# A change to a kernel

A Trainium2 kernel in raw Bass. Each change is traced through the code before it is run; then its result is given, and at the end why.

## The kernel

This version passes the check below. Parts that the changes do not touch are left out, as marked.

~~~python
import itertools
from contextlib import ExitStack
import concourse.bass as bass
import numpy as np
from concourse import mybir
F32 = mybir.dt.float32
F32R = mybir.dt.float32r
BF16 = mybir.dt.bfloat16
ALU = mybir.AluOpType
ACT = mybir.ActivationFunctionType
AX = mybir.AxisListType
P = 128
HI, LO = 0, 1
PASSES = ((HI, HI), (HI, LO), (LO, HI))
D = 512
C = D // P
H = 16
HD = D // H
HG = P // HD
G = H // HG
F = 128
TB = 512
TT = TB // P
# ... lines 24 to 28 left out
FE = 256
UNITS = E + 2
# ... lines 31 to 36 stand in the diff
    return stage[:, n * C * D:(n + 1) * C * D].rearrange("p (c n) -> p c n", c=C)
def x3_slot(stage, n):
    first = UNIT + n % X3_SLOTS * X3_PART
    return stage[:, first:first + X3_PART]
# ... lines 41 to 43 left out
def constants():
    ident = np.eye(P, dtype=np.float32)
    quad = np.arange(P) // HD
    key = np.arange(P) % HD
# ... lines 48 to 67 left out
def decoder_kernel(nc, a, out):
    NB = a["x"].shape[0]
    BLK = a["x"].shape[1] // TB
    NBLK = NB * BLK
    x_blk = a["x"].rearrange("b (k t p) d -> (b k) p t d", t=TT, p=P)
    out_bat = out.rearrange("b (n p) d -> b p n d", p=P)
    x2_dram = nc.dram_tensor("x2_scratch", [NBLK, P, TT * D], F32).ap()
    q_dram = nc.dram_tensor("q_scratch", [NBLK, 2, HD, H * TB], F32).ap()
    x1_dram = nc.dram_tensor("x1_scratch", [NBLK, P, TT * D], F32).ap()
    xq_dram = nc.dram_tensor("xq_scratch", [NBLK, 2, P, C * TB], F32).ap()
    x3_dram = nc.dram_tensor("x3_scratch", [NBLK, P, C * TB], F32).ap()
    with ExitStack() as whole:
        ident = whole.enter_context(nc.sbuf_tensor("ident", [P, P], F32))
        half = whole.enter_context(nc.sbuf_tensor("half", [P, TT], F32))
        stage = whole.enter_context(nc.sbuf_tensor("stage", [P, 3 * C * D], F32))
        with ExitStack() as linear:
            kv_w = linear.enter_context(nc.sbuf_tensor("kv_w", [P, NB, H, HD], F32))
            ks_w = linear.enter_context(nc.sbuf_tensor("ks_w", [P, NB, H, HD], F32))
# ... lines 86 to 93 stand in the diff
    cols = slice(g * HG * TB, (g + 1) * HG * TB)
# ... lines 95 to 101 stand in the diff
    KP_SLOTS, KP_BANKS, BANKS = 6, 4, 3
    MM = C * len(PASSES)
    PARTS = 2
    K3_DMAS, Q_DMAS = 3 * HG, 2 * HG
# ... lines 106 to 122 left out
    def plan(i):
        units = [(key, n) for key in body_jobs(i) for n in range(length(key))]
        steps = []
        for g in range(G):
            part = units[len(units) * g // G:len(units) * (g + 1) // G]
            pieces = []
            for key, group in itertools.groupby(part, lambda unit: unit[0]):
                ns = [n for _, n in group]
                pieces.append((key, ns[0], ns[-1] + 1))
            steps.append(pieces)
# ... lines 133 to 145 stand in the diff
        n_act += key[1] in ("T", "Q", "K", "V")
        n_dve += key[1] != "V"
        ACT_AT[key], DVE_AT[key] = n_act, n_dve
    with ExitStack() as ctx:
        def sb(name, shape, dt=F32):
# ... lines 151 to 157 stand in the diff
        v = sb("v", [P, 2, TT, D])
        kp = sb("kp", [P, KP_SLOTS, HG * F])
# ... lines 160 to 167 left out
        pk = [ctx.enter_context(nc.psum_tensor(f"pr_pk{n}", [P, 512], F32)) for n in range(KP_BANKS)]
        p_kv = ctx.enter_context(nc.psum_tensor("pr_p_kv", [P, 512], F32))
        w_in, x_in = [sem(f"w_in{n}") for n in range(3)], sem("x_in")
        q_out, k3_in = [sem(f"q_out{n}") for n in range(PARTS)], [sem(f"k3_in{n}") for n in range(PARTS)]
        f_in, next_in, const_in, const_set = sem("f_in"), sem("next_in"), sem("const_in"), sem("const_set")
        zero_set = sem("zero_set")
        w_hi, w_lo, f_hi, f_lo = sem("w_hi"), sem("w_lo"), sem("f_hi"), sem("f_lo")
        filled, act_read, dve_read = sem("filled"), sem("act_read"), sem("dve_read")
        kp_full, relu_set, e_set, kp_set = sem("kp_full"), sem("relu_set"), sem("e_set"), sem("kp_set")
        stats_set, aggr_set, var_set = sem("stats_set"), sem("aggr_set"), sem("var_set")
        rstd_set, xn_set = sem("rstd_set"), sem("xn_set")
        kv_step, ks_step, kv_taken, sums_set = sem("kv_step"), sem("ks_step"), sem("kv_taken"), sem("sums_set")
# ... lines 180 to 187 stand in the diff
            def _(sp):
                def load_x(m):
                    if m:
                        sp.wait_ge(filled, POS[(m - 1, "T", TT - 1)] + 1)
                    sp.dma_start(x[:], x_blk[m]).then_inc(x_in, 16)
                def queries_out(m, part):
                    sp.wait_ge(dve_read, DVE_AT[(m, "Q", 2 * part + 1)])
                    groups = slice(2 * part, 2 * part + 2)
                    for s in (HI, LO):
                        for j in range(HG):
                            sp.dma_start(q_dram[m, s].rearrange("d (g j t) -> d g j t", g=G, j=HG)[:, groups, j],
                                         kq[j * HD:(j + 1) * HD, s, groups].bitcast(F32)).then_inc(q_out[part], 16)
                def keys_out(m, part):
                    sp.wait_ge(dve_read, DVE_AT[(m, "K", 2 * part + 1)])
                    if m:
                        sp.wait_ge(kp_full, STEPS * (m - 1) + TT * (2 * part + 2))
# ... lines 204 to 210 left out
                sp.dma_start(ident[:], a["ident"]).then_inc(const_in, 16)
                w_src = a["w_qkv"].rearrange("(c p) (n d) -> p c n d", p=P, n=3)
                for n in range(3):
                    sp.dma_start(staged(stage, n), w_src[:, :, n]).then_inc(w_in[n], 16)
                sp.dma_start(kp[0:3 * HD, 0:G].rearrange("p a f -> p (a f)"), a["features3"]).then_inc(f_in, 16)
                load_x(1)
                for i in range(-1, NBLK - 1):
# ... lines 218 to 222 left out
                    if i == 0:
                        sp.wait_ge(w_lo, 3)
                        sp.dma_start(staged(stage, 1), a["w_out"].rearrange("(c p) n -> p c n", p=P)).then_inc(next_in, 16)
# ... lines 226 to 237 stand in the diff
            @block.gpsimd
            def _(pool):
# ... lines 240 to 242 left out
                nc.gpsimd.memset(ks_w[:], 0.0).then_inc(zero_set, 1)
# ... lines 244 to 248 left out
                reciprocal_std(1)
                pool.wait_ge(zero_set, 1)
# ... lines 251 to 257 stand in the diff
                        nc.gpsimd.tensor_tensor(part, part, slot(step), ALU.add).then_inc(ks_step, 1)
                        if n == 2 * TT - 1 and i + 2 < NBLK:
                            reciprocal_std(i + 2)
            @block.scalar
# ... lines 262 to 268 stand in the diff
                    if kind == "T":
                        nc.scalar.copy(xt[:, HI, :, n * P:(n + 1) * P],
                                       bank_of(key)[:].rearrange("p (c n) -> p c n", c=C)).then_inc(act_read, 1)
                    elif kind == "V":
                        if m >= 2:
                            act.wait_ge(kv_step, STEPS * (m - 1))
                        nc.scalar.copy(v[:, m % 2, n], bank_of(key)[:]).then_inc(act_read, 1)
                    else:
                        if kind == "Q" and m:
                            act.wait_ge(k3_in[n // 2], 16 * K3_DMAS * k_before_q(m))
                        if kind == "K" and m < LAST:
                            act.wait_ge(q_out[n // 2], 16 * Q_DMAS * (m + 1))
                        elif kind == "K":
                            act.wait_ge(k3_in[n // 2], 16 * K3_DMAS * m)
                        nc.scalar.copy(kq[:, HI, n], bank_of(key)[:]).then_inc(act_read, 1)
                split_w(0)
                for t in range(TT):
                    take((0, "T", t))
                split_w(1)
# ... lines 288 to 307 stand in the diff
                        for key in jobs[:1]:
                            take(key)
                        for step in steps[2:]:
# ... lines 311 to 322 stand in the diff
                        dve.wait_ge(x_in, 16 * (m + 1))
                    nc.vector.bn_stats(stats[:, t], x[:, t]).then_inc(stats_set, 1)
                def variance(m):
# ... lines 326 to 330 left out
                    nc.vector.tensor_scalar(mv[:, :, 1], mv[:, :, 1], EPS, None, ALU.add).then_inc(var_set, 1)
# ... lines 332 to 335 left out
                def take(key):
                    kind, n = key[1:]
                    dve.wait_ge(act_read, ACT_AT[key])
                    if kind == "T":
                        part = slice(n * P, (n + 1) * P)
                        nc.vector.tensor_tensor(xt[:, LO, :, part], bank_of(key)[:].rearrange("p (c n) -> p c n", c=C),
                                                xt[:, HI, :, part].bitcast(F32), ALU.subtract).then_inc(dve_read, 1)
                    else:
                        nc.vector.tensor_tensor(kq[:, LO, n], bank_of(key)[:], kq[:, HI, n].bitcast(F32),
                                                ALU.subtract).then_inc(dve_read, 1)
                def take_kv(b):
                    dve.wait_ge(kv_step, STEPS * BLK * (b + 1))
                    if b:
                        dve.wait_ge(filled, POS[(b - 1, "KV")] + 1)
                    nc.vector.tensor_copy(kv_sum[:], p_kv[:]).then_inc(kv_taken, 1)
                def kv_out(b):
                    dve.wait_ge(filled, POS[(b, "KV")] + 1)
                    nc.vector.tensor_copy(kv_w[:, b].rearrange("p h d -> p (h d)"), bank_of((b, "KV"))[:])\
                        .then_inc(dve_read, 1)
                def ks_out(b):
                    if b == 0:
                        dve.wait_ge(zero_set, 2)
                    dve.wait_ge(filled, POS[(b, "KS")] + 1)
                    flat = ks_w[:, b].rearrange("p h d -> p (h d)")
                    for j in range(HG):
# ... lines 361 to 370 stand in the diff
                            kv_out(key[0])
                        elif key[1] == "KS":
                            ks_out(key[0])
                        elif key[1] != "V":
# ... lines 375 to 382 left out
                for t in range(TT):
                    take((0, "T", t))
                split_w(1)
                split_w(2)
                dve.wait_ge(f_hi, 1)
# ... lines 388 to 398 stand in the diff
                        take_all(first)
                        for step in steps[2:]:
                            feature(step)
# ... lines 402 to 404 left out
                                norm(i + 2, t)
                        if g == 1 and i + 2 < NBLK:
# ... lines 407 to 416 stand in the diff
                    n = POS[key] - BANKS
                    if n >= 0 and JOBS[n][1] == "V":
                        pe.wait_ge(act_read, ACT_AT[JOBS[n]])
                    elif n >= 0:
                        pe.wait_ge(dve_read, DVE_AT[JOBS[n]])
                def piece(key, lo, hi):
                    kind = key[1]
# ... lines 424 to 427 left out
                    for n in range(lo, hi):
# ... lines 429 to 433 left out
                        elif kind == "KS":
                            if n % HG == 0:
                                pe.wait_ge(ks_step, STEPS * (BLK * (key[0] + 1) - 1) + TT * (n // HG + 1))
                            mm = nc.tensor.matmul(out[:, 2 * n:2 * n + 2], ks_sum[:, key[0], n * F:(n + 1) * F], ones[:],
                                                  start=True, stop=True, skip_group_check=True)
                        else:
                            c, (s, m) = n // 3, PASSES[n % 3]
# ... lines 441 to 450 stand in the diff
                def ready(key):
                    m, kind = key[:2]
                    if kind == "T":
                        pe.wait_ge(xn_set, TT * m + key[2] + 1)
                    elif kind == "KV":
                        pe.wait_ge(kv_taken, m + 1)
                    elif kind != "KS":
                        if kind == ("Q" if m < LAST else "K") and key[2] == 0:
# ... lines 459 to 482 stand in the diff
                    if first and i:
                        pe.wait_ge(kv_taken, i // BLK)
                    for j in range(HG):
                        h = g * HG + j
                        mm = nc.tensor.matmul(p_kv[j * HD:(j + 1) * HD, g * F:(g + 1) * F],
                                              v[:, i % 2, t, h * HD:(h + 1) * HD], slot(step)[:, j * F:(j + 1) * F],
                                              start=first, stop=last, skip_group_check=True)
                    mm.then_inc(kv_step, 1)
                pe.wait_ge(const_in, 16)
# ... lines 492 to 516 stand in the diff
        1: [("XQ", 1, 0, 12)],
        2: [("R", 0), ("R", 1), ("R", 2), ("R", 3), ("XQ", 2, 0, 12)],
# ... lines 519 to 527 left out
    JOBS = []
# ... lines 529 to 534 left out
    POS = {key: n for n, key in enumerate(JOBS)}
    with ExitStack() as ctx:
        def sb(name, shape, dt=F32):
            return ctx.enter_context(nc.sbuf_tensor("li_" + name, shape, dt))
# ... lines 539 to 545 stand in the diff
        bq = sb("bq", [P, C])
        x = sb("x", [P, TT, D])
# ... lines 548 to 554 stand in the diff
        xq = sb("xq", [P, 2, 2, TB], F32R)
# ... lines 556 to 559 left out
        h_bank = [ctx.enter_context(nc.psum_tensor(f"li_h_bank{n}", [P, 512], F32)) for n in range(HBANKS)]
        bank = [ctx.enter_context(nc.psum_tensor(f"li_bank{n}", [P, 512], F32)) for n in range(BANKS)]
# ... lines 562 to 564 left out
        wo_hi, wo_lo, wq_hi, wq_lo = sem("wo_hi"), sem("wo_lo"), sem("wq_hi"), sem("wq_lo")
        x_in, x1_out = sem("x_in"), sem("x1_out")
        xq_out = [sem(f"xq_out{n}") for n in range(2)]
        h_full, bent_set, exp_set, qp_set = sem("h_full"), sem("bent_set"), sem("exp_set"), sem("qp_set")
# ... lines 569 to 571 left out
        num_full, num_taken = sem("num_full"), sem("num_taken")
# ... lines 573 to 578 left out
        TAKEN = {"XQ": xq_taken, "R": r_taken, "O": o_taken, "T": turn_lo}
# ... lines 580 to 596 stand in the diff
                    sp.dma_start(xq_dram[m].rearrange("s p n -> p s n")[:, :, g * TB:(g + 1) * TB],
                                 xq[:, g % 2].bitcast(F32)).then_inc(xq_out[g % 2], 16)
                sp.dma_start(spread_raw.rearrange("p g n -> p (g n)"), a["spread"]).then_inc(const_in, 16)
# ... lines 600 to 607 stand in the diff
                    if i >= 0 and i + 2 < NBLK and s in (2, 4, 6, 7):
                        load_q(i + 2, (2, 4, 6, 7).index(s))
                    if now and s == 6:
                        sp.wait_ge(o_taken, TT * (i + 1))
                        sp.dma_start(x1_dram[i], x[:].rearrange("p t d -> p (t d)")).then_inc(x1_out, 16)
                    if now and s == 7 and i + 1 < NBLK:
                        sp.wait_ge(x1_out, 16 * (i + 1))
                        sp.wait_ge(xn_set, TT * (i + 1))
                        sp.dma_start(x[:], x_blk[i + 1]).then_inc(x_in, 16)
                    if i == 0 and s == 7:
                        sp.wait_ge(wo_lo, 1)
                        sp.wait_ge(wq_lo, 1)
                        for n, name in enumerate(("WkT", "WvT", "WoT")):
                            sp.dma_start(staged(stage, n), a[name].rearrange("(c p) n -> p c n", p=P)).then_inc(next_in, 16)
# ... lines 622 to 627 left out
            def _(pool):
# ... lines 629 to 635 left out
                def reciprocal_low(i, n):
                    cols = slice(n * TB // 2, (n + 1) * TB // 2)
# ... lines 638 to 658 left out
            def _(act):
# ... lines 660 to 672 left out
                def reciprocal_high(i, n):
                    cols = slice(n * TB // 2, (n + 1) * TB // 2)
                    act.wait_ge(recip_set, 2 * i + n + 1)
                    nc.scalar.copy(rec[:, HI, cols], den[:, 1, cols]).then_inc(rec_hi, 1)
                def normalised(i, g):
# ... lines 678 to 680 left out
                    nc.scalar.copy(u_att[:, HI, g], num[:, g]).then_inc(norm_hi, 1)
                def turned(i, t):
# ... lines 683 to 685 left out
                    nc.scalar.copy(u_ln[:, HI, :, t * P:(t + 1) * P],
                                   bank_of(i, "T", t)[:].rearrange("p (c n) -> p c n", c=C)).then_inc(turn_hi, 1)
                def query(m, g):
# ... lines 689 to 692 left out
                    act.wait_ge(xq_full, G * m + g + 1)
# ... lines 694 to 722 stand in the diff
                            take_den(i)
# ... lines 724 to 732 left out
                    if now and s == 2:
                        for g in range(G):
# ... lines 735 to 748 stand in the diff
                        turned(i, 3)
                turns(slot)
            @block.vector
            def _(dve):
                def reciprocal(i, n):
                    cols = slice(n * TB // 2, (n + 1) * TB // 2)
                    dve.wait_ge(den_set, i + 1)
                    nc.vector.reciprocal(den[:, 1, cols], den[:, 0, cols]).then_inc(recip_set, 1)
# ... lines 757 to 760 left out
                def add_out(i, t):
# ... lines 762 to 771 left out
                    nc.vector.tensor_scalar(mv[:, t, 1:2], mv[:, t, 1:2], EPS, None, ALU.add).then_inc(aggr_set, 1)
# ... lines 773 to 779 left out
                def turned(i, t):
                    part = slice(t * P, (t + 1) * P)
# ... lines 782 to 797 stand in the diff
                def query(m, g):
                    dve.wait_ge(xq_hi, G * m + g + 1)
                    nc.vector.scalar_tensor_tensor(xq[:, g % 2, LO], bank_of(m, "XQ", g)[:], bq[:, g:g + 1],
                                                   xq[:, g % 2, HI].bitcast(F32), ALU.add, ALU.subtract)\
                        .then_inc(xq_taken, 1)
                def slot(i, s, ahead, now, behind):
                    first, second = [(lambda h=h: head(i + 1, h)) if ahead else (lambda: None)
# ... lines 805 to 808 left out
                    if s == 1 and now:
# ... lines 810 to 817 stand in the diff
                        normalise(i, 0)
                    first()
# ... lines 820 to 835 left out
                    if s == 2 and now:
# ... lines 837 to 843 stand in the diff
                    if i == 0 and s == 3:
                        dve.wait_ge(wq_hi, 1)
                        nc.vector.tensor_tensor(wq[:, LO], staged(stage, 2), wq[:, HI].bitcast(F32), ALU.subtract)\
# ... lines 847 to 855 left out
            def _(pe):
                def bank_free(key):
                    n = POS[key] - BANKS
                    if n >= 0:
# ... lines 860 to 866 stand in the diff
                        pe.wait_ge(qp_set, n - HBANKS + 1)
# ... lines 868 to 875 stand in the diff
                        mm = nc.tensor.matmul(p_den[j * HD:(j + 1) * HD, :], ks_w[:, b // BLK, HG * g + j], slot_of(j),
                                              start=(g == 0), stop=(g == G - 1), skip_group_check=True)
# ... lines 878 to 883 left out
                    mm.then_inc(num_full, 1)
# ... lines 885 to 925 left out
                def slot(i, s, ahead, now, behind):
                    for h in range(PER * s, PER * (s + 1) if ahead else 0):
                        head(i + 1, h)
                    for job in PLAN[s]:
                        m = block_of(i, job)
                        if m is None:
                            continue
                        {"XQ": queries, "ND": attend_group, "R": spread_out, "O": out_proj, "T": transposes}[job[0]](
                            m, *job[1:])
# ... lines 935 to 941 left out
def attend_cross(nc, a, NB, BLK, x1_dram, xq_dram, x2_dram, x3_dram, ident, half, stage):
    SU = HG + 1
    SLOTS = 2 * SU
    NBLK = NB * BLK
    QRING = 6
    K3 = 3 * HD
    ROWS = K3 + 1
# ... lines 949 to 952 left out
    ahead = lambda i, g: mx(i + 1, g) if i + 1 < NBLK else []
# ... lines 954 to 966 left out
    LAST_JOBS = [(NBLK - 1, kind, n) for kind in ("R", "O", "T") for n in range(G)]
    JOBS = [key for i in range(NBLK) for key in turn_jobs(i, 2, 5)] + LAST_JOBS
    VECTOR_JOBS = [key for i in range(NBLK) for key in turn_jobs(i, 3, MU) if key[1] not in ("T", "MT")] + LAST_JOBS[:-TT]
    POS = {key: n for n, key in enumerate(JOBS)}
    BANKS, SBANKS = 3, 2
# ... lines 972 to 974 left out
    with ExitStack() as ctx:
        def sb(name, shape, dt=F32):
            return ctx.enter_context(nc.sbuf_tensor("cr_" + name, shape, dt))
        def sem(name):
            return ctx.enter_context(nc.semaphore("cr_" + name))
        wo = sb("wo", [P, 2, C, D], F32R)
# ... lines 981 to 990 left out
        q3 = sb("q3", [ROWS, QRING, HG, TB], F32R)
# ... lines 992 to 1007 left out
        bank = [ctx.enter_context(nc.psum_tensor(f"cr_bank{n}", [P, 512], F32)) for n in range(BANKS)]
# ... lines 1009 to 1011 left out
        w_hi, w_lo, const_in, late_in, zero_set = sem("w_hi"), sem("w_lo"), sem("const_in"), sem("late_in"), sem("zero_set")
# ... lines 1013 to 1016 left out
        q_in = [sem(f"q_in{n}") for n in range(QRING)]
        filled, dve_read, act_read, s_full, s_read = (sem("filled"), sem("dve_read"), sem("act_read"), sem("s_full"),
                                                      sem("s_read"))
        heads_used, num_full, num_taken = sem("heads_used"), sem("num_full"), sem("num_taken")
# ... lines 1021 to 1041 left out
                def load_q(i, g):
                    n = G * i + g
                    if n >= QRING:
                        sp.wait_ge(s_full, SU * (n - QRING + 1))
                    src = xq_dram[i].rearrange("s (j d) (g t) -> s d g j t", j=HG, g=G)
                    for r, s in enumerate((HI, LO, HI)):
                        sp.dma_start(q3[r * HD:(r + 1) * HD, n % QRING].bitcast(F32), src[s, :, g]).then_inc(q_in[n % QRING], 16)
# ... lines 1049 to 1149 left out
                def weights(i, g, lo=0, hi=SU):
                    n = G * i + g
                    if n >= 2 and lo == 0:
                        if (n - 2) % G == G - 1:
                            act.wait_ge(num_full, n - 1)
                        else:
                            act.wait_ge(heads_used, (G - 1) * ((n - 2) // G) + (n - 2) % G + 1)
                    for j in range(lo, hi):
                        act.wait_ge(s_full, SU * n + j + 1)
                        nc.scalar.activation(ring[:, SU * (n % 2) + j], s_bank[(SU * n + j) % SBANKS][:], ACT.Exp,
                                             scale=float(HD) ** -0.5).then_inc(s_read, 1)
# ... lines 1161 to 1418 left out
                def slot(i, g, j):
                    return ring[:, SU * ((G * i + g) % 2) + j]
# ... lines 1421 to 1560 left out
def experts(nc, a, NB, BLK, x2_dram, x3_dram, out_bat, ident, stage):
    HALVES = NB * BLK // 2
    STEPS = HALVES * UNITS
# ... lines 1564 to 1566 left out
    TILES = 2 * TT
# ... lines 1568 to 1570 left out
    JOBS = [("LG", 0, 0), ("LG", 0, 1)]
# ... lines 1572 to 1578 left out
    POS = {key: n for n, key in enumerate(JOBS)}
    def done(n, f, j):
        return 2 * MULS * n + MULS * f + j + 1
    with ExitStack() as ctx:
        def sb(name, shape, dt=F32):
            return ctx.enter_context(nc.sbuf_tensor("ex_" + name, shape, dt))
        def sem(name):
            return ctx.enter_context(nc.semaphore("ex_" + name))
# ... lines 1587 to 1619 left out
        sum_set, w_hi, w_lo, wd_hi, wd_lo = sem("sum_set"), sem("w_hi"), sem("w_lo"), sem("wd_hi"), sem("wd_lo")
# ... lines 1621 to 1627 left out
        own, exp_set, share_set = sem("own"), sem("exp_set"), sem("share_set")
# ... lines 1629 to 1762 left out
                def take(n, f, j, dst, taken, read):
                    act.wait_ge(mul, done(n, f, j))
                    if n or f:
                        act.wait_ge(read, FT * n + f)
                    nc.scalar.copy(dst[:], pg[f][BANK[j]][:]).then_inc(taken, 1)
# ... lines 1768 to 1846 left out
                def chain(n, ins):
                    ins.then_inc(own, 1)
                    dve.wait_ge(own, n)
# ... lines 1850 to 1928 left out
                    nc.vector.scalar_tensor_tensor(acc[:, at], bank_of("D", n, i)[:], share[:, NT * half + at, e:e + 1],
                                                   acc[:, at], ALU.mult, ALU.add).then_inc(d_taken, 1)
# ... lines 1931 to 2079 left out
                            mm = nc.tensor.matmul(bank_of("D", n, i)[:], ht[:, s, f, k, t * P:(t + 1) * P],
                                                  wd[:, n % 2, m, f * D:(f + 1) * D], start=(at == 0),
                                                  stop=(at == 3 * FT - 1))
# ... lines 2083 to 2105 left out
    features = np.zeros((P, G, HG, F), np.float32)
# ... lines 2107 to 2138 left out
~~~

## The check

Each version is built for the chip and then run in the instruction-level simulator with its race detector on. The run must end, and the outputs must be finite and agree with the reference within bounds. A version can fail by a data race, a semaphore race, a deadlock, NaN or inf, wrong values, a read of memory that it has not written, or a refusal by the build. The simulator fills memory that was never written with NaN and refuses most reads of bytes that still belong to an earlier tile.

## Change 1, to the kernel above

~~~diff
--- before.py
+++ after.py
@@ -31,6 +31,7 @@
 FT = FE // P
 UNIT = 2 * C * FE + FT * D
 X3_SLOTS = 3
+QSLOTS = 8
 X3_PART = FT * TB
 EPS = 1e-5
 def staged(stage, n):
@@ -86,8 +87,17 @@
             f_w = linear.enter_context(nc.sbuf_tensor("f_w", [3 * HD, H, F], F32R))
             qk3 = linear.enter_context(nc.sbuf_tensor("qk3", [3 * HD, H, TB], F32R))
             q_in = [linear.enter_context(nc.semaphore(f"li_q_in{g}")) for g in range(G)]
-            project(nc, a, NBLK, BLK, x_blk, q_dram, ident, f_w, qk3, q_in, kv_w, ks_w, half, stage)
-            attend_linear(nc, a, NBLK, BLK, x_blk, q_dram, x1_dram, xq_dram, ident, f_w, qk3, q_in, kv_w, ks_w, half, stage)
+            with nc.sbuf_tensor("w_kv", [P, 2, 2, C, D], F32R) as w_kv:
+                pass
+            qp = linear.enter_context(nc.sbuf_tensor("qp", [P, QSLOTS, TB], F32))
+            with nc.sbuf_tensor("qp_rest", [P, H - QSLOTS, TB], F32) as qp_rest:
+                pass
+            wq = linear.enter_context(nc.sbuf_tensor("wq", [P, 2, C, D], F32R))
+            def first_heads(h):
+                return qp[:, h] if h < QSLOTS else qp_rest[:, h - QSLOTS]
+            project(nc, a, NBLK, BLK, x_blk, q_dram, ident, f_w, qk3, q_in, kv_w, ks_w, w_kv, first_heads, half, stage)
+            attend_linear(nc, a, NBLK, BLK, x_blk, q_dram, x1_dram, xq_dram, ident, f_w, qk3, q_in, kv_w, ks_w, qp, first_heads,
+                          wq, half, stage)
         attend_cross(nc, a, NB, BLK, x1_dram, xq_dram, x2_dram, x3_dram, ident, half, stage)
         experts(nc, a, NB, BLK, x2_dram, x3_dram, out_bat, ident, stage)
 def load_group(sp, q_dram, b, g, q3, landed):
@@ -95,7 +105,7 @@
     for r, part in enumerate((HI, LO, HI)):
         sp.dma_start(q3[r * HD:(r + 1) * HD].bitcast(F32).rearrange("p h t -> p (h t)")[:, cols],
                      q_dram[b, part][:, cols]).then_inc(landed, 16)
-def project(nc, a, NBLK, BLK, x_blk, q_dram, ident, f_w, k3, q_in, kv_w, ks_w, half, stage):
+def project(nc, a, NBLK, BLK, x_blk, q_dram, ident, f_w, k3, q_in, kv_w, ks_w, w_kv, first_heads, half, stage):
     NB = NBLK // BLK
     STEPS = G * TT
     LAST = NBLK - 1
@@ -133,13 +143,22 @@
         return steps
     PLANS = {i: plan(i) for i in range(-1, NBLK)}
     def ends(i, g):
-        if i == LAST:
-            return [(LAST, "Q", g - 1)] if g else []
         return [key for key, _, hi in PLANS[i][g] if hi == length(key)]
+    steps_of = lambda i, g: [("F", STEPS * i + TT * g + t) for t in range(TT)]
+    heads_of = lambda g: [("H", HG * g + j) for j in range(HG)]
+    LAST_STEPS = [steps_of(LAST, 0), steps_of(LAST, 1)]
+    for g in range(2):
+        LAST_STEPS.append([key for pair in zip(steps_of(LAST, g + 2), heads_of(g)) for key in pair])
+    LAST_STEPS += [heads_of(2), heads_of(3)]
+    AT = {("F", n): n for n in range(STEPS * LAST)}
+    for key in itertools.chain(*LAST_STEPS):
+        AT[key] = len(AT)
+    def bent_by_vector(key):
+        return key[0] == "H" and key[1] % HG > 0
     JOBS = [(0, "T", t) for t in range(TT)]
     for i in range(-1, NBLK):
         JOBS += body_jobs(i)
-    JOBS += [(1, "KV"), (1, "KS")]
+    JOBS += [(1, "KS"), (1, "KV")]
     POS = {key: n for n, key in enumerate(JOBS)}
     ACT_AT, DVE_AT, n_act, n_dve = {}, {}, 0, 0
     for key in JOBS:
@@ -151,7 +170,7 @@
             return ctx.enter_context(nc.sbuf_tensor("pr_" + name, shape, dt))
         def sem(name):
             return ctx.enter_context(nc.semaphore("pr_" + name))
-        w = sb("w", [P, 2, 3, C, D], F32R)
+        w_q = sb("w_q", [P, 2, C, D], F32R)
         x = sb("x", [P, TT, D])
         xt = sb("xt", [P, 2, C, TB], F32R)
         kq = sb("kq", [P, 2, C, TB], F32R)
@@ -180,8 +199,14 @@
         def bank_of(key):
             return pj[POS[key] % BANKS]
         k_before_q = lambda m: m if m < LAST else m + 1
+        def weights(s, n):
+            return w_kv[:, s, n - 1] if n else w_q[:, s]
         def slot(n):
             return kp[:, n % KP_SLOTS]
+        def made(key):
+            return slot(key[1]) if key[0] == "F" else first_heads(key[1])
+        def pk_of(key):
+            return pk[AT[key] % KP_BANKS]
         f_raw = kp[0:3 * HD, 0:G].rearrange("p a (j f) -> p (a j) f", f=F)
         with nc.Block() as block:
             @block.sync
@@ -226,12 +251,24 @@
                         sp.dma_start(staged(stage, 2), a["WqT"].rearrange("(c p) n -> p c n", p=P)).then_inc(next_in, 16)
                     if m + 2 < NBLK:
                         load_x(m + 2)
-                for part in range(PARTS):
-                    for g in (2 * part, 2 * part + 1):
-                        sp.wait_ge(q_out[part], 16 * Q_DMAS)
-                        sp.wait_ge(kp_full, STEPS * LAST + TT * (g + 1))
-                        load_group(sp, q_dram, 0, g, k3, q_in[g])
-                    queries_out(LAST, part)
+                def first_queries(g):
+                    sp.wait_ge(q_out[g // 2], 16 * Q_DMAS)
+                    sp.wait_ge(kp_full, AT[steps_of(LAST, g)[-1]] + 1)
+                    load_group(sp, q_dram, 0, g, k3, q_in[g])
+                def second_queries(g):
+                    sp.wait_ge(q_out[g // 2], 16 * Q_DMAS * 2)
+                    sp.wait_ge(kp_full, AT[heads_of(g)[-1]] + 1)
+                    load_group(sp, q_dram, 1, g, k3, q_in[g])
+                first_queries(0)
+                first_queries(1)
+                first_queries(2)
+                second_queries(0)
+                first_queries(3)
+                queries_out(LAST, 0)
+                second_queries(1)
+                second_queries(2)
+                second_queries(3)
+                queries_out(LAST, 1)
                 for part in range(PARTS):
                     sp.wait_ge(q_out[part], 16 * Q_DMAS * NBLK)
                 sp.wait_ge(next_in, 32)
@@ -251,7 +288,7 @@
                 for i in range(NBLK):
                     for n in range(STEPS):
                         step = STEPS * i + n
-                        pool.wait_ge(kp_set, step + 1)
+                        pool.wait_ge(kp_set, AT[("F", step)] + 1)
                         if n // TT == 0 and step >= STEPS or n % TT:
                             pool.wait_ge(ks_step, step)
                         part = ks_sum[:, i // BLK, n // TT * HG * F:(n // TT + 1) * HG * F]
@@ -262,7 +299,7 @@
             def _(act):
                 def split_w(n):
                     act.wait_ge(w_in[n], 16)
-                    nc.scalar.copy(w[:, HI, n], staged(stage, n)).then_inc(w_hi, 1)
+                    nc.scalar.copy(weights(HI, n), staged(stage, n)).then_inc(w_hi, 1)
                 def take(key):
                     m, kind, n = key
                     act.wait_ge(filled, POS[key] + 1)
@@ -288,20 +325,26 @@
                 split_w(2)
                 act.wait_ge(f_in, 16)
                 nc.scalar.copy(f_w[:], f_raw).then_inc(f_hi, 1)
-                def feature(step):
-                    if step >= KP_SLOTS:
+                def feature(key):
+                    at, step = AT[key], key[1]
+                    if key[0] == "F" and step >= KP_SLOTS:
                         act.wait_ge(kv_step, step - KP_SLOTS + 1)
                         act.wait_ge(ks_step, step - KP_SLOTS + 1)
-                    elif step == 0:
+                    elif key == ("F", 0):
                         act.wait_ge(f_lo, 1)
-                    act.wait_ge(kp_full, step + 1)
-                    nc.scalar.activation(slot(step), pk[step % KP_BANKS][:], ACT.Relu, scale=-1.0)\
-                        .then_inc(relu_set, 1)
-                    act.wait_ge(relu_set, step + 1)
-                    nc.scalar.activation(slot(step), slot(step), ACT.Exp, scale=-1.0).then_inc(e_set, 1)
-                for i in range(-1, NBLK):
+                    if bent_by_vector(key):
+                        act.wait_ge(relu_set, at + 1)
+                        nc.scalar.activation(made(key), made(key), ACT.Exp).then_inc(e_set, 1)
+                        return
+                    act.wait_ge(kp_full, at + 1)
+                    if at:
+                        act.wait_ge(relu_set, at)
+                    nc.scalar.activation(made(key), pk_of(key)[:], ACT.Relu, scale=-1.0).then_inc(relu_set, 1)
+                    act.wait_ge(relu_set, at + 1)
+                    nc.scalar.activation(made(key), made(key), ACT.Exp, scale=-1.0).then_inc(e_set, 1)
+                for i in range(-1, LAST):
                     for g in range(G):
-                        steps = [STEPS * i + n for n in range(TT * g, TT * g + TT)] if i >= 0 else []
+                        steps = steps_of(i, g) if i >= 0 else []
                         jobs = [key for key in ends(i, g) if key[1] in ("T", "Q", "K", "V")]
                         for step in steps[:2]:
                             feature(step)
@@ -311,12 +354,18 @@
                             feature(step)
                         for key in jobs[1:]:
                             take(key)
-                take((LAST, "Q", G - 1))
+                for n, steps in enumerate(LAST_STEPS):
+                    for step in steps[:2]:
+                        feature(step)
+                    if n >= 2:
+                        take((LAST, "Q", n - 2))
+                    for step in steps[2:]:
+                        feature(step)
             @block.vector
             def _(dve):
                 def split_w(n):
                     dve.wait_ge(w_hi, n + 1)
-                    nc.vector.tensor_tensor(w[:, LO, n], staged(stage, n), w[:, HI, n].bitcast(F32),
+                    nc.vector.tensor_tensor(weights(LO, n), staged(stage, n), weights(HI, n).bitcast(F32),
                                             ALU.subtract).then_inc(w_lo, 1)
                 def tile_stats(m, t):
                     if t == 0:
@@ -361,10 +410,21 @@
                         last = nc.vector.tensor_copy(flat[:, j * HD:(H - HG + j) * HD + G:HG * HD + 1],
                                                      bank_of((b, "KS"))[:, 2 * j:2 * (H - HG + j) + 1:2 * HG])
                         last.then_inc(*((dve_read, 1) if j == HG - 1 else (sums_set, 1)))
-                def feature(step):
-                    dve.wait_ge(e_set, step + 1)
-                    nc.vector.scalar_tensor_tensor(slot(step), pk[step % KP_BANKS][:], 0.0, slot(step),
-                                                   ALU.max, ALU.add).then_inc(kp_set, 1)
+                def bend(key):
+                    dve.wait_ge(kp_full, AT[key] + 1)
+                    dve.wait_ge(relu_set, AT[key])
+                    if key == heads_of(0)[1]:
+                        dve.wait_ge(filled, POS[(LAST, "V", TT - 1)] + 1)
+                    nc.vector.tensor_scalar(made(key), pk_of(key)[:], 0.0, None, ALU.min).then_inc(relu_set, 1)
+                def feature(key):
+                    dve.wait_ge(e_set, AT[key] + 1)
+                    nc.vector.scalar_tensor_tensor(made(key), pk_of(key)[:], 0.0, made(key), ALU.max, ALU.add)\
+                        .then_inc(kp_set, 1)
+                def last_features(steps, following):
+                    for key, after in zip(steps, following):
+                        if after and bent_by_vector(after):
+                            bend(after)
+                        feature(key)
                 def take_all(keys):
                     for key in keys:
                         if key[1] == "KV":
@@ -388,11 +448,11 @@
                 low_rows = slice(2 * HD, 3 * HD)
                 nc.vector.tensor_tensor(f_w[low_rows], f_raw[low_rows], f_w[low_rows].bitcast(F32), ALU.subtract)\
                     .then_inc(f_lo, 1)
-                for i in range(-1, NBLK):
+                for i in range(-1, LAST):
                     if i == KV_BODY:
                         take_kv(0)
                     for g in range(G):
-                        steps = [STEPS * i + n for n in range(TT * g, TT * g + TT)] if i >= 0 else []
+                        steps = steps_of(i, g) if i >= 0 else []
                         first, jobs = ends(i, g)[:1], ends(i, g)[1:]
                         for step in steps[:2]:
                             feature(step)
@@ -407,10 +467,18 @@
                             for t in range(TT):
                                 tile_stats(i + 2, t)
                             variance(i + 2)
-                take((LAST, "Q", G - 1))
-                take_kv(1)
+                flat = list(itertools.chain(*LAST_STEPS)) + [None]
+                for n, steps in enumerate(LAST_STEPS):
+                    first = AT[steps[0]] - AT[flat[0]]
+                    following = flat[first + 1:first + 1 + len(steps)]
+                    last_features(steps[:2], following[:2])
+                    if n >= 2:
+                        take((LAST, "Q", n - 2))
+                    last_features(steps[2:], following[2:])
+                    if n == 4:
+                        take_kv(1)
+                ks_out(1)
                 kv_out(1)
-                ks_out(1)
             @block.tensor
             def _(pe):
                 def bank_free(key):
@@ -441,10 +509,10 @@
                             g = key[2]
                             cols = slice(g * P, (g + 1) * P)
                             if kind == "V":
-                                mm = nc.tensor.matmul(out[:], xt[:, s, c, cols], w[:, m, 2, c], start=(n == 0),
+                                mm = nc.tensor.matmul(out[:], xt[:, s, c, cols], weights(m, 2)[:, c], start=(n == 0),
                                                       stop=(n == MM - 1))
                             else:
-                                mm = nc.tensor.matmul(out[:], w[:, s, "QK".index(kind), c, cols], xt[:, m, c],
+                                mm = nc.tensor.matmul(out[:], weights(s, "QK".index(kind))[:, c, cols], xt[:, m, c],
                                                       start=(n == 0), stop=(n == MM - 1))
                     if hi == length(key):
                         mm.then_inc(filled, 1)
@@ -459,24 +527,31 @@
                             pe.wait_ge(dve_read, DVE_AT[(m, "T", TT - 1)])
                         if m == 0 and key[2] == 0:
                             pe.wait_ge(w_lo, "QKV".index(kind) + 1)
+                def pk_free(key):
+                    if AT[key] >= KP_BANKS:
+                        pe.wait_ge(kp_set, AT[key] - KP_BANKS + 1)
                 def features(i, n):
                     g, t = n // TT, n % TT
-                    step = STEPS * i + n
+                    key = ("F", STEPS * i + n)
                     if t == 0 and g % 2 == 0:
                         pe.wait_ge(k3_in[g // 2], 16 * K3_DMAS * (i + 1))
-                    if step == 0:
+                    if key[1] == 0:
                         pe.wait_ge(f_lo, 1)
-                    if step >= KP_BANKS:
-                        pe.wait_ge(kp_set, step - KP_BANKS + 1)
+                    pk_free(key)
                     for j in range(HG):
-                        mm = nc.tensor.matmul(pk[step % KP_BANKS][:, j * F:(j + 1) * F],
-                                              k3[:, g * HG + j, t * P:(t + 1) * P], f_w[:, g * HG + j], start=True,
-                                              stop=True, skip_group_check=True)
+                        mm = nc.tensor.matmul(pk_of(key)[:, j * F:(j + 1) * F], k3[:, g * HG + j, t * P:(t + 1) * P],
+                                              f_w[:, g * HG + j], start=True, stop=True, skip_group_check=True)
                     mm.then_inc(kp_full, 1)
+                def head(h):
+                    key = ("H", h)
+                    if h % HG == 0:
+                        pe.wait_ge(q_in[h // HG], 48)
+                    pk_free(key)
+                    nc.tensor.matmul(pk_of(key)[:], f_w[:, h], k3[:, h], start=True, stop=True).then_inc(kp_full, 1)
                 def kv(i, n):
                     g, t = n // TT, n % TT
                     step = STEPS * i + n
-                    pe.wait_ge(kp_set, step + 1)
+                    pe.wait_ge(kp_set, AT[("F", step)] + 1)
                     if g == 0:
                         pe.wait_ge(act_read, ACT_AT[(i, "V", t)])
                     first, last = i % BLK == 0 and n == 0, i % BLK == BLK - 1 and t == TT - 1
@@ -492,25 +567,31 @@
                 pe.wait_ge(const_set, 2)
                 for t in range(TT):
                     piece((0, "T", t), 0, TT)
-                for i in range(-1, NBLK):
+                for i in range(-1, LAST):
                     for g in range(G):
-                        if 0 <= i < LAST or i == LAST and g == 0:
-                            for t in range(TT):
-                                features(i, TT * g + t)
-                        for key, lo, hi in PLANS[i][g] if i < LAST else []:
+                        for t in range(TT if i >= 0 else 0):
+                            features(i, TT * g + t)
+                        for key, lo, hi in PLANS[i][g]:
                             piece(key, lo, hi)
                         for t in range(TT if i >= 0 else 0):
                             kv(i, TT * g + t)
-                            if i == LAST:
-                                if g + 1 < G:
-                                    features(i, TT * (g + 1) + t)
-                                piece((LAST, "Q", g), MM // TT * t, MM // TT * (t + 1))
-                                if g + 1 == G and t:
-                                    piece((1, "KS"), HG * (t - 1), HG * t)
+                for t in range(TT):
+                    features(LAST, t)
+                for g in range(G):
+                    for t in range(TT):
+                        kv(LAST, TT * g + t)
+                        if g + 1 < G:
+                            features(LAST, TT * (g + 1) + t)
+                        piece((LAST, "Q", g), MM // TT * t, MM // TT * (t + 1))
+                        if g:
+                            head(HG * (g - 1) + t)
+                for t in range(TT):
+                    head(HG * (G - 1) + t)
+                    piece((1, "KS"), HG * t, HG * (t + 1))
                 piece((1, "KV"), 0, length((1, "KV")))
-                piece((1, "KS"), HG * (G - 1), HG * G)
-def attend_linear(nc, a, NBLK, BLK, x_blk, q_dram, x1_dram, xq_dram, ident, f_w, q3, q_in, kv_w, ks_w, half, stage):
-    SLOTS, PER, QSLOTS, HBANKS, BANKS = 8, 2, 8, 3, 3
+def attend_linear(nc, a, NBLK, BLK, x_blk, q_dram, x1_dram, xq_dram, ident, f_w, q3, q_in, kv_w, ks_w, qp, first_heads, wq,
+                  half, stage):
+    SLOTS, PER, HBANKS, BANKS = 8, 2, 3, 3
     MM = C * len(PASSES)
     PLAN = {
         0: [("ND", 3), ("XQ", 0, 0, 12)],
@@ -539,7 +620,6 @@
         def sem(name):
             return ctx.enter_context(nc.semaphore("li_" + name))
         wo = sb("wo", [P, 2, C, D], F32R)
-        wq = sb("wq", [P, 2, C, D], F32R)
         spread = sb("spread", [P, G, P], F32R)
         rec = sb("rec", [P, 2, TB], F32R)
         bias = sb("bias", [P, D])
@@ -548,7 +628,6 @@
         u_att = sb("u_att", [P, 2, C, TB], F32R)
         u_ln = sb("u_ln", [P, 2, C, TB], F32R)
         xn = sb("xn", [P, 2, D])
-        qp = sb("qp", [P, QSLOTS, TB])
         num = sb("num", [P, G, TB])
         den = sb("den", [P, 2, TB])
         tiny = sb("tiny", [P, 1])
@@ -580,17 +659,17 @@
         spread_raw = den[:, 0].rearrange("p (g n) -> p g n", g=G)
         def bank_of(i, kind, n):
             return bank[POS[(i, kind, n)] % BANKS]
-        def bent_by_vector(n):
-            return n < H and n % 2 == 1
+        def slot_free(engine, n):
+            engine.wait_ge(num_full, n // HG + 1 if n < QSLOTS else (n + H - QSLOTS) // HG + 1)
         def turns(slot):
             for i in range(-1, NBLK + 1):
                 for s in range(SLOTS):
-                    slot(i, s, 0 <= i + 1 < NBLK, 0 <= i < NBLK, 0 <= i - 1 < NBLK)
+                    slot(i, s, 0 < i + 1 < NBLK, 0 <= i < NBLK, 0 <= i - 1 < NBLK)
         with nc.Block() as block:
             @block.sync
             def _(sp):
                 def load_q(b, g):
-                    sp.wait_ge(h_full, H * (b - 1) + HG * (g + 1))
+                    sp.wait_ge(h_full, H * (b - 2) + HG * (g + 1))
                     load_group(sp, q_dram, b, g, q3, q_in[g])
                 def query_out(m, g):
                     sp.wait_ge(xq_taken, G * m + g + 1)
@@ -600,8 +679,6 @@
                 sp.dma_start(bq[:], a["bqT"]).then_inc(const_in, 16)
                 sp.dma_start(bias[:], a["b_out"].broadcast_to([P, D])).then_inc(const_in, 16)
                 sp.dma_start(x[:], x_blk[0]).then_inc(x_in, 16)
-                for g in range(G):
-                    load_q(1, g)
                 def slot(i, s, ahead, now, behind):
                     if behind and s in (1, 2, 3, 7):
                         query_out(i - 1, (1, 2, 3, 7).index(s))
@@ -694,29 +771,23 @@
                     nc.scalar.activation(xq[:, g % 2, HI], bank_of(m, "XQ", g)[:], ACT.Identity, bias=bq[:, g:g + 1])\
                         .then_inc(xq_hi, 1)
                 def slot(i, s, ahead, now, behind):
+                    if i == -1 and s == 0:
+                        nc.scalar.copy(wo[:, HI], staged(stage, 1)).then_inc(wo_hi, 1)
                     for h in range(PER * s, PER * (s + 1) if ahead else 0):
-                        n = H * (i + 1) + h
+                        n = H * i + h
                         if now and s == 0 and h == 1:
                             take_den(i)
                         if now and s == 1 and h == PER + 1:
                             reciprocal_high(i, 1)
-                        if n >= QSLOTS:
-                            act.wait_ge(num_full, (n - QSLOTS) // HG + 1)
-                        if bent_by_vector(n):
-                            act.wait_ge(bent_set, n + 1)
-                            nc.scalar.activation(qp[:, n % QSLOTS], qp[:, n % QSLOTS], ACT.Exp).then_inc(exp_set, 1)
-                            continue
+                        slot_free(act, n)
                         act.wait_ge(h_full, n + 1)
-                        if n and bent_by_vector(n - 1):
-                            act.wait_ge(bent_set, n)
                         nc.scalar.activation(qp[:, n % QSLOTS], h_bank[n % HBANKS][:], ACT.Relu, scale=-1.0)\
                             .then_inc(bent_set, 1)
                         act.wait_ge(bent_set, n + 1)
                         nc.scalar.activation(qp[:, n % QSLOTS], qp[:, n % QSLOTS], ACT.Exp, scale=-1.0)\
                             .then_inc(exp_set, 1)
-                    if i == -1 and s == 2:
-                        nc.scalar.copy(wo[:, HI], staged(stage, 1)).then_inc(wo_hi, 1)
                     if i == 0 and s == 3:
+                        act.wait_ge(num_full, G)
                         nc.scalar.copy(wq[:, HI], staged(stage, 2)).then_inc(wq_hi, 1)
                     if now and s == 0:
                         if not ahead:
@@ -735,14 +806,14 @@
                             normalised(i, g)
                     if behind and s == 2:
                         query(i - 1, 2)
-                    if ahead and s in (3, 5):
+                    if (ahead or i == -1) and s in (3, 5):
                         take_num(i + 1, (s - 3) // 2)
                     if behind and s == 6:
                         query(i - 1, 3)
                     if now and s == 6:
                         turned(i, 0)
                         turned(i, 1)
-                    if ahead and s == 7:
+                    if (ahead or i == -1) and s == 7:
                         take_num(i + 1, 2)
                     if now and s == 7:
                         turned(i, 2)
@@ -782,16 +853,8 @@
                     dve.wait_ge(turn_hi, TT * i + t + 1)
                     nc.vector.tensor_tensor(u_ln[:, LO, :, part], bank_of(i, "T", t)[:].rearrange("p (c n) -> p c n", c=C),
                                             u_ln[:, HI, :, part].bitcast(F32), ALU.subtract).then_inc(turn_lo, 1)
-                def bend(n):
-                    if n >= QSLOTS:
-                        dve.wait_ge(num_full, (n - QSLOTS) // HG + 1)
-                    dve.wait_ge(h_full, n + 1)
-                    if n:
-                        dve.wait_ge(bent_set, n)
-                    nc.vector.tensor_scalar(qp[:, n % QSLOTS], h_bank[n % HBANKS][:], 0.0, None, ALU.min)\
-                        .then_inc(bent_set, 1)
                 def head(i, h):
-                    n = H * i + h
+                    n = H * (i - 1) + h
                     dve.wait_ge(exp_set, n + 1)
                     nc.vector.scalar_tensor_tensor(qp[:, n % QSLOTS], h_bank[n % HBANKS][:], 0.0, qp[:, n % QSLOTS],
                                                    ALU.max, ALU.add).then_inc(qp_set, 1)
@@ -810,8 +873,6 @@
                         reciprocal(i, 1)
                     if s == 6 and now:
                         add_out(i, 3)
-                    if i == -1:
-                        bend(PER * s + 1)
                     if s == 2 and behind:
                         query(i - 1, 1)
                     if s == 2 and now:
@@ -837,7 +898,7 @@
                         normalise(i, 3)
                     if s == 6 and now:
                         norm(i, 3)
-                    if i == -1 and s == 4:
+                    if i == -1 and s == 0:
                         dve.wait_ge(wo_hi, 1)
                         nc.vector.tensor_tensor(wo[:, LO], staged(stage, 1), wo[:, HI].bitcast(F32), ALU.subtract)\
                             .then_inc(wo_lo, 1)
@@ -860,7 +921,7 @@
                         m, kind, index = JOBS[n]
                         pe.wait_ge(TAKEN[kind], 4 * m + index + 1)
                 def head(b, h):
-                    n = H * b + h
+                    n = H * (b - 1) + h
                     if h % HG == 0:
                         pe.wait_ge(q_in[h // HG], 48 * (b + 1))
                     if n >= HBANKS:
@@ -868,8 +929,9 @@
                     nc.tensor.matmul(h_bank[n % HBANKS][:], f_w[:, h], q3[:, h], start=True, stop=True).then_inc(h_full, 1)
                 def attend_group(b, g):
                     n = G * b + g
-                    pe.wait_ge(qp_set, H * b + HG * (g + 1))
-                    slot_of = lambda j: qp[:, (HG * n + j) % QSLOTS]
+                    if b:
+                        pe.wait_ge(qp_set, H * (b - 1) + HG * (g + 1))
+                    slot_of = lambda j: qp[:, (HG * n + j) % QSLOTS] if b else first_heads(HG * g + j)
                     if g == 0 and b:
                         pe.wait_ge(den_set, b)
                     for j in range(HG):
~~~

### Trace

1. Hunks in order:
- `QSLOTS` becomes global.
- The `linear` scope allocates `w_kv` and releases it, then `qp`, then `qp_rest` (released), then `wq`.
- `project` signature; `AT`, `LAST_STEPS`, `bent_by_vector`; the order of `(1,"KS")` and `(1,"KV")` in `JOBS`.
- `w` splits into `w_q` and `w_kv`; helpers `made`, `pk_of`, `weights`.
- Sync queue: `first_queries`, `second_queries`. Pool: wait on `kp_set` through `AT`.
- Scalar and vector: `feature`, `bend`, `last_features`, LAST loops. Tensor: `head`, `pk_free`, LAST loop, KS before KV.
- `attend_linear`: local `qp`/`wq`, the block 0 heads and `bend` are gone; head numbers start at block 1; `slot_free`, `load_q`, the `wo` copy, the wait before `wq`, `take_num` and `slot_of` change.

2. Space and aliasing. `w_kv` is 2·2·4·512·4 = 32768 B per partition. `qp` is 8·512·4 = 16384 and `qp_rest` the same, so the pair covers `w_kv`. `wq` is 2·4·512·4 = 16384 and lands on `qp_rest`, given the context-managed release. `project` held 48 KiB in `w`; it now has 32 + 16 KiB. `attend_linear` loses 32 KiB locally and gains it outside. Totals match.

3. Do head writes destroy K or V weights still in use? H0 writes `qp[:,0]`, the HI K weights. The tensor queue runs all `PLANS[i][g]` pieces with i < LAST, K and V of LAST included, before any head; LAST-time Q pieces use `w_q`. The Trainium skill's TensorE page states that matmuls complete in program order, so `act.wait_ge(kp_full, at + 1)` covers those reads. The scalar engine has also taken every V. The vector engine takes no V, and `dve.wait_ge(filled, POS[(LAST, "V", TT - 1)] + 1)` gives it the edge before its first bend.

4. Does `AT` match the tensor order? Relative to LAST: F0–F7 are 0–7. At g=1 each t issues `features(LAST, 8+t)`, then `head(t)`: F8=8, H0=9, F9=10, H1=11, …, H3=15. At g=2: F12=16, H4=17, …, H7=23. At g=3: H8–H11 = 24–27; the final loop gives 28–31. The zip lists give the same order, so `kp_full`, `kp_set` and `pk_of` agree.

5. Can `relu_set`, fed by two engines, be met by the wrong increment? A scalar relu waits `relu_set >= at`; `bend` waits `relu_set >= AT[key]`; each adds one. For H9 (25) and H10 (26) on the vector queue, the second bend waits for the first. The chain is serial, so value at+1 always means key at. `e_set` comes only from scalar and `kp_set` only from vector.

6. Does bending ahead deadlock? Before `feature(F9)` the vector queue runs `bend(H1)`, needing `kp_full` 12. Tensor H1 needs `kp_set >= 8`, key 7, already finished; the preceding `kv(5)` needs F5. `bend(H3)` precedes `feature(F11)`: tensor H3 needs `kp_set >= 12`, H1, finished two groups earlier. `bend(H10)` precedes `feature(H9)`: it needs `kp_set >= 23`, F15, finished in list 3. Scalar F9 needs `kv_step` and `ks_step` for step 4 back from the end of its ring (steps 0–3 of LAST), all earlier. No cycle.

7. Do Q takes starve banks? Q3's bank needs Q0 read; Q0 is taken in list 2, before tensor g=3 needs it, and the heads of list 2 do not depend on Q3. KS needs Q1 (list 3); KV needs Q2 (list 4). `take_kv(1)` after list 4 needs the last `kv`, issued before H11. `ks_out(1)` then `kv_out(1)` matches the new `JOBS` and `filled` order.

8. Sync queue. `first_queries(0)` waits for F3 of LAST; head 0 waits 48. `first_queries(2)` waits F11, which precedes H3, needed by `second_queries(0)`; `first_queries(3)` waits F15, ahead of H8 and H12. `second_queries(3)` waits H15 and no tensor wait in this block depends on it. Each group's k3 region is rewritten only after its last reader.
`second_queries(0)` wants `q_out` from two blocks while `queries_out(LAST, 0)` comes later, so NBLK = 2 would hang. NBLK is not printed; `m >= 2`, `BLK` accumulation and `load_x(m + 2)` point to more than two blocks. The `KV_BODY` line is left out, but `pe.wait_ge(kv_taken, i // BLK)` forces its take by body BLK, below LAST when BLK is at least 2.
Could another block's DMAs satisfy `q_out` early? Taking K of a block before LAST waits for that block's `q_out` count, so earlier blocks have fully landed.

9. Bank sharing. The scalar relu and the vector feature of one key are ordered by `e_set`; the bend by `relu_set`; the next tensor write by `kp_set`. A later bend touches another of four banks. Head operands are a [96,128] F32R stationary and a [96,512] moving one into one full bank, the form used before in `attend_linear`.

10. `attend_linear` counts. Head (1,0) has n=0 and waits `q_in` 48·2 = 96: first plus second loads. `load_q(2,g)` waits `h_full >= HG*(g+1)`, block 1's heads; `q_in` then reaches 144, as block 2 asks. `slot_free`: n=0 needs `num_full` 1, n=7 needs 2; n=8 needs (8+8)//4+1 = 5, group 0 of block 1, which used slots 0–3. `attend_group(1,0)` waits `qp_set` 4, and its slots (16+j)%8 match the n%8 written. Block 0 reads `first_heads` with no wait, its data being from the preceding Block.

11. `wq` over heads 8–15: scalar waits `num_full >= G`, all four groups of block 0, before the HI half; the vector engine writes LO only after `wq_hi`. `wo` moves to slot −1, s=0, where `stage` was loaded under `next_in` in `project`. `take_num` keeps its i = −1 case explicitly. A hidden line that uses `ahead` on the scalar queue is left out.

12. Values: the vector path is min(x,0), exp, plus max(x,0); the scalar path is relu(−x), exp with scale −1, plus max. Both give the same feature.

13. Weighing. No fault follows from the printed lines; the remaining doubts are the block count, hidden uses of `ahead`, and use of the released handle `w_kv`. The riskiest new access is heads over `w_kv`, closed by `kp_full` and the `filled` wait in `bend`; next is `wq` over `qp_rest`, closed by `act.wait_ge(num_full, G)`. The forecast is a pass.

Verdict before the run: it passes the check (chance of passing: 82 in 100).

### Result

The version passed the check. It also gave the right result on a Trainium2 chip.

## Why change 1 passed

A near version failed with a data race:

~~~text
PsumBankConflict: PSUM bank conflict (core 0): DVE READ(pr_pj1) and the earlier PE WRITE(pr_pj1) both use PSUM bank 1, partitions 0-31, and nothing orders them: the earlier instruction is PE instruction #2360 and engine DVE is only synchronized with PE instructions through #2356.
Prior Instruction I-5728 :  PE Matmult out=[dt.float32@pr_pj1_set+384:[[512, 128], [1, 128]]] in=[dt.float32@ident_set:[[128, 128], [1, 128]], dt.float32@pr_kv_sum_set+384:[[512, 128], [1, 128]]] start_tensor_calc=True stop_tensor_calc=True is_transpose=True tile_size=(128, 128) tile_position=(0, 0)  update:S[pr_filled]++1
[cut]
~~~

From that version to this one:

~~~diff
--- before.py
+++ after.py
@@ -159,5 +159,5 @@
     for i in range(-1, NBLK):
         JOBS += body_jobs(i)
-    JOBS += [(1, "KV"), (1, "KS")]
+    JOBS += [(1, "KS"), (1, "KV")]
     POS = {key: n for n, key in enumerate(JOBS)}
     ACT_AT, DVE_AT, n_act, n_dve = {}, {}, 0, 0
@@ -478,6 +478,6 @@
                     if n == 4:
                         take_kv(1)
+                ks_out(1)
                 kv_out(1)
-                ks_out(1)
             @block.tensor
             def _(pe):
~~~

The delicate spot is `filled`, one counter whose value is read as a position: consumers wait for `POS[key] + 1`, so `JOBS` must list jobs in the order in which the tensor queue finishes them. This change makes that queue finish `piece((1, "KS"), ...)` in the final head loop and only then issue `piece((1, "KV"), ...)`. `JOBS += [(1, "KS"), (1, "KV")]` matches it: the KS increment meets the wait in `ks_out(1)`, the KV increment the one in `kv_out(1)`.

The near version kept KV before KS in `JOBS`. The KS increment then met `dve.wait_ge(filled, POS[(b, "KV")] + 1)`, and the vector engine read the KV bank while the transposes into it were unordered with the read. The message shows this: PE #2360 is a transpose of `pr_kv_sum_set+384` into `pr_pj1` that itself updates `pr_filled`, while DVE is ordered only through #2356, likely the last KS matmul, four instructions earlier. The cut message names no DVE instruction; the reader is likely `kv_out(1)`. The rule, that a counting wait names a job only if increments come in list order, follows from the code.

The second hunk puts the vector reads in that order too; alone, the first hunk already makes the `kv_out` wait correct (not run).

The trace in hindsight. The forecast was right. Step 7 decided it with "matches the new `JOBS` and `filled` order", though it gave this one line and step 13 named other accesses as the riskiest.

One false detail: step 6 says H1 was "finished two groups earlier" than H3. Both are in `heads_of(0)` and in one list; H1 is key 11 and H3 key 15, four keys apart. The `kp_set` value of 12 and the conclusion stand.

Step 2 assumed that released space is reused, step 8 guessed the block count, and step 11 left `ahead` on hidden lines. The pass settles the builder's acceptance and, for the tested inputs, the doubt about two blocks, since `second_queries(0)` would hang with `NBLK` of 2.

To carry over. When a change reorders jobs that share one counting semaphore, compare the order in which the producer queue finishes them with the list from which the wait values are computed, down to the last two jobs.
